# A change to a kernel

A Trainium2 kernel in raw Bass. Each change is traced through the code before it is run; then its result is given, and at the end why.

## The inputs

From the reference program:

~~~python
kernel_name = 'mk_flamingo_gated_d1_seqx_r8_2be15c'
~~~

The reference program's inputs, by name, type and shape:

~~~text
x: float32 [8, 128, 128]
ctx_1024: float32 [8, 128, 128]
g_xattn: float32 [1]
g_ffn: float32 [1]
L0_xattn_Wq: float32 [128, 128]
L0_xattn_bq: float32 [128]
L0_xattn_Wkv: float32 [128, 256]
L0_xattn_bkv: float32 [256]
L0_xattn_Wout: float32 [128, 128]
L0_xattn_bout: float32 [128]
L0_ffn_Wg: float32 [8, 128]
L0_ffn_W1: float32 [8, 512, 128]
L0_ffn_b1: float32 [8, 512]
L0_ffn_Wo: float32 [128, 256]
L0_ffn_bo: float32 [128]
~~~

## The kernel

This version passes the check below. Parts that the changes do not touch are left out, as marked.

~~~python
import concourse.bass as bass
from concourse import mybir
from contextlib import ExitStack
def flamingo_gated_block(nc, x, ctx_in, g_xattn, g_ffn, Wq, bq, Wkv, bkv, Wout, bout, Wg, W1, b1, Wo, bo, out):
    fp32, fp32r, u32 = mybir.dt.float32, mybir.dt.float32r, mybir.dt.uint32
    ALU, ACT, AX = mybir.AluOpType, mybir.ActivationFunctionType, mybir.AxisListType
    T, P, D = x.shape
    NH = 16
    HD = D // NH
    NG = 4
    HG = NH // NG
    GP = P // NG
    SCALE = float(HD) ** -0.5
    NE, H2, _ = W1.shape
    NC = H2 // P
    HH = H2 // 2
    PH = HH // NC
    LN_EPS, TOP_EPS = 1e-5, 1e-9
    T0 = 2
    RB = 4
    PAIRS = NE // 2
    GL = NE - 1
    es = ExitStack()
    with es:
        def sb(name, shape, dt=fp32):
            return es.enter_context(nc.sbuf_tensor(name, shape, dt))
        def sem(name):
            return es.enter_context(nc.semaphore(name))
# ... lines 29 to 56 left out
        wgT = sb("wgT", [D, NE])
# ... lines 58 to 84 left out
        xn2T = sb("xn2T", [D, 2, P])
        x_hi = sb("x_hi", [D, T, P], fp32r)
        x_lo = sb("x_lo", [D, T, P], fp32r)
        lg = sb("lg", [P, T, NE])
        lmax = sb("lmax", [P, RB])
        lsub = sb("lsub", [P, RB, NE])
        pe8 = sb("pe8", [P, RB, NE])
# ... lines 92 to 106 left out
        w_hi = sb("w_hi", [D, NE, H2], fp32r)
        w_lo = sb("w_lo", [D, NE, H2], fp32r)
        sig = sb("sig", [P, 3, 2, HH])
        gl = sb("gl", [P, GL, HH])
        gacc = sb("gacc", [P, 2, HH])
        gsum = sb("gsum", [P, 2, HH])
        gb = sb("gb", [P, HH])
# ... lines 114 to 116 left out
        ps = es.enter_context(nc.psum_tensor("ps", [P, 8, 512], fp32))
        MXB, SCB, PVB, AB, WB, OB = 0, 2, 4, 5, 6, 7
# ... lines 119 to 125 left out
        (s_setup, s_AT, s_AP, s_MX, s_mT, s_SC, s_PV, s_OT, s_aT, s_OP, s_XT, s_RT, s_WT, s_FF, s_GT, s_WO) = [
            sem(n) for n in ("s_setup", "s_AT", "s_AP", "s_MX", "s_mT", "s_SC", "s_PV", "s_OT", "s_aT", "s_OP",
                             "s_XT", "s_RT", "s_WT", "s_FF", "s_GT", "s_WO")]
        (a_tanh, a_setup, a_xc, a_hi, a_exp, a_o, a_aT, a_xT, a_lg, a_re, a_wh, a_sum, a_sig, a_gT) = [
            sem(n) for n in ("a_tanh", "a_setup", "a_xc", "a_hi", "a_exp", "a_o", "a_aT", "a_xT", "a_lg", "a_re",
                             "a_wh", "a_sum", "a_sig", "a_gT")]
        (v_chain, v_masks, v_idle, v_wqk, v_bout, v_var, v_xres, v_xn, v_qk, v_v, v_lo, v_max, v_mm, v_at, v_x1, v_var2, v_xn2,
         v_x2, v_route, v_comb, v_b1, v_wo, v_wl, v_woT, v_ones, v_g, v_gs, v_y) = [
            sem(n) for n in ("v_chain", "v_masks", "v_idle", "v_wqk", "v_bout", "v_var", "v_xres", "v_xn", "v_qk", "v_v", "v_lo",
                             "v_max", "v_mm", "v_at", "v_x1", "v_var2", "v_xn2", "v_x2", "v_route", "v_comb",
                             "v_b1", "v_wo", "v_wl", "v_woT", "v_ones", "v_g", "v_gs", "v_y")]
        (p_zero, p_ident, p_const, p_iota, p_rstd, p_km, p_qh, p_ql, p_rstd2, p_wa, p_acc, p_res, p_x1) = [
            sem(n) for n in ("p_zero", "p_ident", "p_const", "p_iota", "p_rstd", "p_km", "p_qh", "p_ql", "p_rstd2", "p_wa",
                             "p_acc", "p_res", "p_x1")]
        block = es.enter_context(nc.Block())
        def bc(ap, n):
            return ap.unsqueeze(2).to_broadcast([ap.shape[0], ap.shape[1], n])
        def rep(ap, n):
            return ap.unsqueeze(1).to_broadcast([ap.shape[0], n, ap.shape[1]])
        def on(t):
            return 0 <= t < T
        BUSY = (5, 1, 3, 2, 1, 3, 5, 4, 3)
        EARLY = 7
        ROUTE = {EARLY + 1: (2, 3), EARLY + 2: (4, 5), EARLY + 3: (6,), EARLY + 4: (7,), EARLY + 5: (8,),
                 EARLY + 6: (9, 10), EARLY + 7: (11,)}
        ROUTE_STAGES = 12
        steps = range(-2, T + 2)
        @block.sync
        def _(sp):
            xt = x.rearrange("t p d -> p t d")
            w1t = W1.rearrange("e (p c) d -> p e (c d)", c=NC)
            sp.dma_start(xs[:, 0:T0], xt[:, 0:T0]).then_inc(d_x[0], 16)
            sp.dma_start(wq[:, :], Wq).then_inc(d_wq, 16)
            sp.dma_start(bvb[:, :], bkv.partition_broadcast(P)).then_inc(d_bv, 16)
# ... lines 160 to 162 left out
            sp.dma_start(cs[:, T0:T], ctx_in.rearrange("t p d -> p t d")[:, T0:T]).then_inc(d_c[1], 16)
            sp.dma_start(b1s[:, :, :], b1.rearrange("e (p c) -> p e c", c=NC)).then_inc(d_b1, 16)
            sp.dma_start(wout[:, :], Wout).then_inc(d_wout, 16)
            sp.dma_start(bob[:, :], bo.partition_broadcast(P)).then_inc(d_bo, 16)
# ... lines 167 to 176 left out
        def _(pool):
# ... lines 178 to 194 left out
            def biased_w1(e):
                pool.wait_ge(v_b1, e + 1)
                w = w1[:, e, :].rearrange("p (c d) -> p c d", c=NC)
                nc.gpsimd.tensor_tensor(w, w, bc(w1b[:, e, :], D), ALU.add).then_inc(p_wa, 1)
            def masked(t):
                hm = bc(head_mask[:, :], P)
# ... lines 201 to 205 left out
                nc.gpsimd.tensor_tensor(k_hi_m[:, t % 2], rep(qk_hi[:, t % 3, 1, :].bitcast(fp32), HG), hm,
                                        ALU.mult).then_inc(p_km, 1)
                if t >= 3:
                    pool.wait_ge(s_SC, NG * (t - 2))
                nc.gpsimd.tensor_tensor(q_hi_m[:, t % 3], rep(qk_hi[:, t % 3, 0, :].bitcast(fp32), HG), hm,
                                        ALU.mult).then_inc(p_qh, 1)
                pool.wait_ge(v_lo, t + 1)
                nc.gpsimd.tensor_tensor(q_lo_m[:, t % 3], rep(qk_lo[:, t % 3, 0, :].bitcast(fp32), HG), hm,
                                        ALU.mult).then_inc(p_ql, 1)
                if t == 0:
                    pool.wait_ge(v_var, 2)
                    nc.gpsimd.tensor_tensor(rstd[:, T0:T], var_eps[:, T0:T], half_pow[:, T0:T],
                                            ALU.pow).then_inc(p_rstd, 1)
            def bias_residual(b):
                t = RB * b
                pool.wait_ge(v_route, ROUTE_STAGES * (b + 1))
                if b:
                    pool.wait_ge(p_res, 2 * b)
                nc.gpsimd.tensor_tensor(bo_share[:, :, :], rep(bob_t[:, :], RB), bc(scomb[:, t:t + RB], D),
                                        ALU.mult).then_inc(p_res, 1)
                pool.wait_ge(p_res, 2 * b + 1)
                nc.gpsimd.tensor_tensor(x1[:, t:t + RB, :], x1[:, t:t + RB, :], bo_share[:, :, :],
                                        ALU.add).then_inc(p_res, 1)
            for i in steps:
                if on(i + 2):
# ... lines 231 to 233 left out
                if i == -1:
                    pool.wait_ge(v_bout, 1)
                    nc.gpsimd.tensor_tensor(x1[:, :, :], xs[:, :, :], rep(boutb[:, :], T), ALU.add).then_inc(p_x1, 1)
                if i == T:
                    bias_residual(0)
# ... lines 239 to 243 left out
            for t in range(T):
                if t == RB:
                    bias_residual(1)
                for e in range(1, NE - 2):
                    pool.wait_ge(v_g, NE * t + e + 1)
                    if e > 1:
                        pool.wait_ge(p_acc, (NE - 3) * t + e - 1)
                    nc.gpsimd.tensor_tensor(gacc[:, t % 2, :], gacc[:, t % 2, :], gl[:, e % GL, :],
                                            ALU.add).then_inc(p_acc, 1)
        @block.scalar
        def _(act):
            ct = ctx_in.rearrange("t p d -> p t d")
            act.dma_start(cs[:, 0:T0], ct[:, 0:T0]).then_inc(d_c[0], 16)
            act.dma_start(wkv[:, :], Wkv).then_inc(d_wkv, 16)
            act.dma_start(bqk[:, 0:1], bq.unsqueeze(1)).then_inc(d_bqk, 16)
            act.dma_start(bqk[:, 1:3], bkv.rearrange("(d two) -> d two", two=2)).then_inc(d_bqk, 16)
            act.wait_ge(d_g, 32)
            nc.scalar.activation(tanh_g[:, :], gates[:, :], ACT.Tanh).then_inc(a_tanh, 1)
            def row_sum(e, c):
                if c == 0:
                    act.wait_ge(d_w1[e // 2], 16)
                if e >= 1 or c >= 1:
                    act.wait_ge(a_sum, NC * e + c)
                nc.scalar.activation(w_copy[:, :], w1[:, e, D * c:D * (c + 1)], ACT.Copy,
                                     accum_out=wsum[:, e, c:c + 1]).then_inc(a_sum, 1)
            def exp(t, g):
                act.wait_ge(s_SC, NG * t + g + 1)
                if t >= 2:
                    act.wait_ge(s_PV, NG * (t - 2) + g + 1)
                nc.scalar.activation(probs[:, t % 2, g, :], ps[:, SCB + g % 2, :], ACT.Exp).then_inc(a_exp, 1)
            def logits_out(t):
                act.wait_ge(s_RT, t + 1)
                nc.scalar.copy(lg[:, t, :], ps[:, OB, 0:NE]).then_inc(a_lg, 1)
            def router_exp(b):
                act.wait_ge(v_route, ROUTE_STAGES * b + 2)
                nc.scalar.activation(pe8[:, :, :], lsub[:, :, :], ACT.Exp).then_inc(a_re, 1)
            def sigmoid(n):
                act.wait_ge(s_FF, n + 1)
                if n >= 3:
                    act.wait_ge(v_g, 2 * (n - 2))
                b = 2 * (n % 3)
                nc.scalar.activation(
                    sig[:, n % 3, :, :].rearrange("p e (c h) -> p e c h", c=NC),
                    ps[:, b:b + 2, :].rearrange("p e (c h) -> p e c h", c=NC)[:, :, :, PH:P],
                    ACT.Sigmoid).then_inc(a_sig, 1)
            def hidden_out(t):
                act.wait_ge(s_GT, t + 1)
                if t >= 2:
                    act.wait_ge(s_WO, t - 1)
                nc.scalar.copy(gT[:, t % 2, :, :], ps[:, 6, 0:2 * P]).then_inc(a_gT, 1)
            for i in steps:
                if on(i + 2):
                    t = i + 2
                    act.wait_ge(s_AT, t + 1)
                    if t >= 2:
                        act.wait_ge(s_AP, t - 1)
                    nc.scalar.copy(xcT[:, t % 2, :], ps[:, AB, 0:2 * P]).then_inc(a_xc, 1)
                if on(i - 1):
                    t = i - 1
                    act.wait_ge(s_PV, NG * (t + 1))
                    if t >= 2:
                        act.wait_ge(s_OT, t - 1)
                    nc.scalar.copy(o_sb[:, t % 2, :, :], ps[:, PVB, :]).then_inc(a_o, 1)
                if 3 <= i < T + 1:
                    logits_out(i - 3)
# ... lines 309 to 315 left out
                if on(i + 2):
                    t = i + 2
                    act.wait_ge(v_qk, t + 1)
                    if t >= 3:
                        act.wait_ge(s_SC, NG * (t - 2))
                        act.wait_ge(p_ql, t - 2)
                    nc.scalar.copy(qk_hi[:, t % 3, :, :], qk[:, t % 2, :, :]).then_inc(a_hi, 1)
                if i > -2 and on(i + 2):
                    row_sum(i + 2, 1)
                if on(i):
                    act.wait_ge(s_WT, i + 1)
                    nc.scalar.copy(w_hi[:, i, :], ps[:, WB, :]).then_inc(a_wh, 1)
                if i == T:
                    sigmoid(1)
                    sigmoid(2)
                if on(i - 1):
                    t = i - 1
                    act.wait_ge(s_aT, t + 1)
                    if t >= 2:
                        act.wait_ge(s_OP, t - 1)
                    nc.scalar.copy(attT[:, t % 2, :], ps[:, OB, 0:P]).then_inc(a_aT, 1)
                if on(i):
                    exp(i, 2)
# ... lines 339 to 346 left out
                if i == -2:
                    for c in range(NC):
                        row_sum(0, c)
                if i == T:
                    sigmoid(3)
                    sigmoid(4)
                if on(i - 2):
                    t = i - 2
                    act.wait_ge(s_XT, t + 1)
                    if t >= 2:
                        act.wait_ge(s_RT, t - 1)
                        act.wait_ge(v_x2, t - 1)
                    nc.scalar.copy(xn2T[:, t % 2, :], ps[:, OB, 0:P]).then_inc(a_xT, 1)
                if i >= T:
                    sigmoid(5 + i - T)
                    logits_out(i - 2)
                if i == T + 1:
                    hidden_out(0)
            for n in range(EARLY, T * PAIRS):
                sigmoid(n)
                if n % PAIRS == 2:
                    hidden_out(n // PAIRS - 1)
                if n == EARLY:
                    router_exp(1)
            hidden_out(T - 1)
        @block.vector
        def _(dve):
            chain = [0]
            def link(ins):
                chain[0] += 1
                ins.then_inc(v_chain, 1)
                dve.wait_ge(v_chain, chain[0])
            def statistics(n, tiles):
                dve.wait_ge(d_x[n], 16)
                for t in tiles:
                    last = nc.vector.bn_stats(stats[:, t, :], xs[:, t, :])
                link(last)
                for t in tiles:
                    last = nc.vector.bn_aggr(mv[:, t, :], stats[:, t, :])
                link(last)
                nc.vector.tensor_scalar(var_eps[:, tiles[0]:tiles[-1] + 1], mv[:, tiles[0]:tiles[-1] + 1, 1],
                                        LN_EPS, None, ALU.add).then_inc(v_var, 1)
            nc.vector.memset(idle[:, :], 0.0).then_inc(v_idle, 1)
            statistics(0, range(0, T0))
# ... lines 391 to 393 left out
            nc.vector.tensor_reduce(row_mask[:, :], ident[:, :].rearrange("p (g c) -> p c g", g=NG)[:, 0:HG, :],
                                    AX.X, ALU.add).then_inc(v_masks, 1)
            link(nc.vector.tensor_reduce(group_mask[:, :], ident[:, :].rearrange("p (g c) -> p g c", g=NG),
                                         AX.X, ALU.add))
            nc.vector.tensor_copy(ones_r[:, :, :], bc(group_mask[:, :], P)).then_inc(v_ones, 1)
            def bias_shares(e):
                dve.wait_ge(a_sum, NC * (e + 1))
                if e == 0:
                    dve.wait_ge(d_b1, 16)
                link(nc.vector.tensor_tensor(w1b[:, e, :], b1s[:, e, :], wsum[:, e, :], ALU.subtract))
                nc.vector.tensor_scalar(w1b[:, e, :], w1b[:, e, :], 1.0 / D, None, ALU.mult).then_inc(v_b1, 1)
            def normalized(t):
                if t in (0, T0):
                    dve.wait_ge(p_rstd, 1 + (t == T0))
                if t >= 3:
                    dve.wait_ge(s_AT, t - 2)
                nc.vector.tensor_scalar(xn[:, t % 3, :], xs[:, t, :], mv[:, t, 0:1], rstd[:, t:t + 1],
                                        ALU.subtract, ALU.mult).then_inc(v_xn, 1)
            def maxima(t, g):
                dve.wait_ge(s_MX, NG * t + g + 1)
                if g == 0 and t >= 2:
                    dve.wait_ge(s_mT, t - 1)
                if g == 0 and t == 0:
                    dve.wait_ge(p_const, 4)
                nc.vector.tensor_reduce(neg_max[:, t % 2, GP * g:GP * g + HG],
                                        ps[:, MXB + g % 2, :].rearrange("p (r j) -> p r j", r=HG),
                                        AX.X, ALU.max, negate=True).then_inc(v_max, 1)
            def route(b, stages):
                t0 = RB * b
                L = lg[:, t0:t0 + RB, :]
                for k in stages:
                    if k > 0:
                        dve.wait_ge(v_route, ROUTE_STAGES * b + k)
                    if k == 0:
                        dve.wait_ge(a_lg, t0 + RB)
                        last = nc.vector.tensor_reduce(lmax[:, :], L, AX.X, ALU.max)
                    elif k == 1:
                        last = nc.vector.tensor_tensor(lsub[:, :, :], L, bc(lmax[:, :], NE), ALU.subtract)
                    elif k == 2:
                        dve.wait_ge(a_re, b + 1)
                        last = nc.vector.tensor_reduce(psum8[:, :], pe8[:, :, :], AX.X, ALU.add)
                    elif k == 3:
                        last = nc.vector.reciprocal(prec8[:, :], psum8[:, :])
                    elif k == 4:
                        last = nc.vector.tensor_tensor(pr8[:, :, :], pe8[:, :, :], bc(prec8[:, :], NE), ALU.mult)
                    elif k == 5:
                        for n in range(RB):
                            last = nc.vector.max(top8[:, n, :], pr8[:, n, :])
                    elif k == 6:
                        for n in range(RB):
                            nc.vector.max_index(idx8[:, n, :], top8[:, n, :], pr8[:, n, :])
                        last = nc.vector.tensor_tensor(s2[:, :], top8[:, :, 0], top8[:, :, 1], ALU.add)
                    elif k == 7:
                        nc.vector.tensor_copy(idxf[:, :, :], idx8[:, :, 0:2])
                        last = nc.vector.tensor_scalar(s2[:, :], s2[:, :], TOP_EPS, None, ALU.add)
                    elif k == 8:
                        if b == 0:
                            dve.wait_ge(p_iota, NE)
                        for n in range(2):
                            nc.vector.tensor_tensor(eq8[:, n, :, :], rep(iota8[:, :], RB), bc(idxf[:, :, n], NE),
                                                    ALU.is_equal)
                        last = nc.vector.reciprocal(r2[:, :], s2[:, :])
                    elif k == 9:
                        last = nc.vector.tensor_tensor(w2[:, :, :], top8[:, :, 0:2], bc(r2[:, :], 2), ALU.mult)
                    elif k == 10:
                        nc.vector.tensor_tensor(scomb[:, t0:t0 + RB], w2[:, :, 0], w2[:, :, 1], ALU.add)
                        for n in range(2):
                            last = nc.vector.tensor_tensor(eq8[:, n, :, :], eq8[:, n, :, :], bc(w2[:, :, n], NE),
                                                           ALU.mult)
                    else:
                        last = nc.vector.tensor_tensor(comb[:, t0:t0 + RB, :], eq8[:, 0, :, :], eq8[:, 1, :, :],
                                                       ALU.add)
                    last.then_inc(v_route, 1)
            def gated(n):
                t = n // PAIRS
                if n in (0, RB * PAIRS):
                    dve.wait_ge(v_route, ROUTE_STAGES * (n // (RB * PAIRS) + 1))
                dve.wait_ge(a_sig, n + 1)
                for e in (2 * (n % PAIRS), 2 * (n % PAIRS) + 1):
                    if e == 0:
                        dst = gacc[:, t % 2, :]
                        if t >= 2:
                            dve.wait_ge(v_gs, t - 1)
                    else:
                        dst = gl[:, e % GL, :]
                        if t >= 1 and e < NE - 2:
                            dve.wait_ge(p_acc, (NE - 3) * (t - 1) + e)
                    h4 = ps[:, 2 * (n % 3) + e % 2, :].rearrange("p (c h) -> p c h", c=NC)
                    nc.vector.scalar_tensor_tensor(
                        dst.rearrange("p (c h) -> p c h", c=NC), h4[:, :, 0:PH], comb[:, t, e:e + 1],
                        sig[:, n % 3, e % 2, :].rearrange("p (c h) -> p c h", c=NC),
                        ALU.mult, ALU.mult).then_inc(v_g, 1)
            def experts_sum(t):
                dve.wait_ge(v_g, NE * (t + 1))
                link(nc.vector.tensor_tensor(gb[:, :], gl[:, (NE - 2) % GL, :], gl[:, (NE - 1) % GL, :], ALU.add))
                dve.wait_ge(p_acc, (NE - 3) * (t + 1))
                if t >= 2:
                    dve.wait_ge(s_GT, t - 1)
                nc.vector.tensor_tensor(gsum[:, t % 2, :], gb[:, :], gacc[:, t % 2, :], ALU.add).then_inc(v_gs, 1)
            def result(t):
                if t % RB == 0:
                    dve.wait_ge(p_res, 2 * (t // RB + 1))
                dve.wait_ge(s_WO, t + 1)
                if t >= 2:
                    dve.wait_ge(d_out[t % 2], 16 * (t // 2))
                nc.vector.tensor_tensor(y[:, t % 2, :], ps[:, 7, 0:D], x1[:, t, :], ALU.add).then_inc(v_y, 1)
            normalized(0)
            normalized(1)
            dve.wait_ge(d_wq, 16)
            nc.vector.tensor_scalar(wqk[:, 0, :], wq[:, :], SCALE, None, ALU.mult)
            dve.wait_ge(d_wkv, 16)
            kv = wkv[:, :].rearrange("p (d two) -> p two d", two=2)
            nc.vector.tensor_copy(wqk[:, 1, :], kv[:, 0, :])
            nc.vector.tensor_copy(wv[:, :], kv[:, 1, :]).then_inc(v_wqk, 1)
            dve.wait_ge(d_bqk, 32)
            link(nc.vector.tensor_scalar(bqk[:, 0:1], bqk[:, 0:1], SCALE, None, ALU.mult))
            for i in steps:
                if i == 1:
                    dve.wait_ge(s_setup, 1)
                    nc.vector.tensor_copy(woT[:, :, :], ps[:, OB, 0:2 * P].rearrange("p (k d) -> p k d", k=2))
                    nc.vector.tensor_copy(wgT[:, :], ps[:, OB, 2 * P:2 * P + NE]).then_inc(v_woT, 1)
                if on(i + 1):
                    maxima(i + 1, 0)
                    maxima(i + 1, 1)
                if on(i - 1):
                    t = i - 1
                    dve.wait_ge(s_OT, t + 1)
                    o = ps[:, OB, :].rearrange("p (h c) -> p h c", c=GP)
                    if t >= 2:
                        dve.wait_ge(s_aT, t - 1)
                    link(nc.vector.reciprocal(rden[:, :], o[:, :, HD]))
                    nc.vector.tensor_tensor(att[:, t % 2, :].rearrange("p (h c) -> p h c", c=HD), o[:, :, 0:HD],
                                            bc(rden[:, :], HD), ALU.mult).then_inc(v_at, 1)
                if i == T - 2:
                    route(0, range(0, 2))
                if i == T - 1:
                    route(0, range(2, 8))
                if i == T:
                    gated(0)
                    gated(1)
                if on(i + 2):
                    t = i + 2
                    dve.wait_ge(s_AP, t + 1)
                    nc.vector.tensor_tensor(qk[:, t % 2, :, :], ps[:, AB, 0:2 * P].rearrange("p (k d) -> p k d", k=2),
                                            bc(bqk[:, 0:2], P), ALU.add).then_inc(v_qk, 1)
                    if t == 0:
                        dve.wait_ge(d_bv, 16)
                        dve.wait_ge(p_const, 5)
                    if t >= 3:
                        dve.wait_ge(s_PV, NG * (t - 2))
                    nc.vector.tensor_tensor(v_pad[:, t % 3, :, 0:HD],
                                            ps[:, AB, 2 * P:3 * P].rearrange("p (h c) -> p h c", c=HD),
                                            bvb[:, :].rearrange("p (h c two) -> p h c two", c=HD, two=2)[:, :, :, 1],
                                            ALU.add).then_inc(v_v, 1)
                if on(i + 1):
                    maxima(i + 1, 2)
                if i == 0:
                    dve.wait_ge(d_wout, 16)
                    nc.vector.tensor_scalar(wout_t[:, :], wout[:, :], tanh_g[:, 0:1], None, ALU.mult)
                    dve.wait_ge(d_bo, 16)
                    nc.vector.tensor_scalar(bob_t[:, :], bob[:, :], tanh_g[:, 1:2], None, ALU.mult).then_inc(v_xres, 1)
                    dve.wait_ge(d_wo, 16)
                    nc.vector.tensor_scalar(wo_t[:, :].rearrange("d (c p) -> d c p", c=NC),
                                            wo[:, :].rearrange("d (p c) -> d c p", c=NC),
                                            tanh_g[:, 1:2], None, ALU.mult).then_inc(v_wo, 1)
                if on(i + 2):
                    t = i + 2
# ... lines 561 to 576 left out
                if on(i - 1):
                    t = i - 1
                    dve.wait_ge(s_OP, t + 1)
                    if t == 0:
                        dve.wait_ge(p_x1, 1)
                    ins = nc.vector.tensor_tensor(x1[:, t, :], ps[:, OB, 0:D], x1[:, t, :], ALU.add)
                    ins.then_inc(v_x1, 1)
                    dve.wait_ge(v_x1, t + 1)
                    link(nc.vector.bn_stats(stats2[:, t % 2, :], x1[:, t, :]))
                    link(nc.vector.bn_aggr(mv2[:, t % 2, :], stats2[:, t % 2, :]))
                    nc.vector.tensor_scalar(var2[:, t % 2:t % 2 + 1], mv2[:, t % 2, 1:2], LN_EPS, None,
                                            ALU.add).then_inc(v_var2, 1)
                if i == T - 1:
                    route(0, range(8, ROUTE_STAGES))
                if i == T:
                    gated(2)
                if on(i + 1):
                    t = i + 1
                    dve.wait_ge(s_mT, t + 1)
                    if t >= 2:
                        dve.wait_ge(s_SC, NG * (t - 1))
                    nc.vector.tensor_tensor(max_m[:, t % 2, :, :], rep(ps[:, WB, 0:P], HG), bc(row_mask[:, :], P),
                                            ALU.mult).then_inc(v_mm, 1)
                if i == -1:
                    normalized(2)
                    dve.wait_ge(a_tanh, 1)
                    dve.wait_ge(d_bout, 16)
                    nc.vector.tensor_scalar(boutb[:, :], boutb[:, :], tanh_g[:, 0:1], None,
                                            ALU.mult).then_inc(v_bout, 1)
                if on(i + 4) and i > -2:
                    normalized(i + 4)
                if on(i - 1):
                    t = i - 1
                    dve.wait_ge(p_rstd2, t + 1)
                    if t >= 2:
                        dve.wait_ge(s_XT, t - 1)
                    nc.vector.tensor_scalar(xn2[:, t % 2, :], x1[:, t, :], mv2[:, t % 2, 0:1],
                                            rstd2[:, t % 2:t % 2 + 1], ALU.subtract, ALU.mult).then_inc(v_xn2, 1)
                if i == T:
                    gated(3)
                if on(i - 2):
                    t = i - 2
                    dve.wait_ge(a_xT, t + 1)
                    link(nc.vector.tensor_scalar(x_hi[:, t, :], xn2T[:, t % 2, :], 1.0, None, ALU.add))
                    nc.vector.scalar_tensor_tensor(x_lo[:, t, :], xn2T[:, t % 2, :], 1.0,
                                                   x_hi[:, t, :].bitcast(fp32), ALU.add,
                                                   ALU.subtract).then_inc(v_x2, 1)
                if i == T:
                    gated(4)
                    experts_sum(0)
                    gated(5)
                if i == T + 1:
                    gated(6)
                    route(1, range(0, 2))
            for n in range(EARLY, T * PAIRS):
                gated(n)
                if n in ROUTE:
                    route(1, ROUTE[n])
# ... lines 635 to 641 left out
        def _(pe):
            mm = nc.tensor.matmul
            def max_scores(t, g):
                n = NG * t + g
                if g == 0:
                    pe.wait_ge(p_km, t + 1)
                    if t == 0:
                        pe.wait_ge(v_ones, 1)
                if n >= 2:
                    pe.wait_ge(v_max, n - 1)
                r = slice(GP * g, GP * (g + 1))
                mm(ps[:, MXB + g % 2, :], qk_hi[r, t % 3, 0, :], k_hi_m[r, t % 2, :, :], start=True,
                   stop=True).then_inc(s_MX, 1)
            def scores(t, g):
                n = NG * t + g
# ... lines 657 to 661 left out
                o = ps[:, SCB + g % 2, :]
                mm(o, qk_hi[r, t % 3, 1, :], q_hi_m[r, t % 3, :, :], start=True, stop=False)
                mm(o, qk_hi[r, t % 3, 1, :], q_lo_m[r, t % 3, :, :], start=False, stop=False)
                mm(o, qk_lo[r, t % 3, 1, :], q_hi_m[r, t % 3, :, :], start=False, stop=False)
                if g == 0:
                    pe.wait_ge(v_mm, t + 1)
                mm(o, ones_r[:, g, :], max_m[:, t % 2, :, :], start=False, stop=True).then_inc(s_SC, 1)
            def weighted(t, g):
                pe.wait_ge(a_exp, NG * t + g + 1)
                if g == 0 and t >= 1:
                    pe.wait_ge(a_o, t)
                for r in range(HG):
                    last = mm(ps[GP * r:GP * (r + 1), PVB, P * g:P * (g + 1)], v_pad[:, t % 3, HG * g + r, :],
                              probs[:, t % 2, g, P * r:P * (r + 1)], start=True, stop=True)
                last.then_inc(s_PV, 1)
            def logits(t):
                pe.wait_ge(a_xT, t + 1)
                mm(ps[:, OB, 0:NE], xn2T[:, t % 2, :], wgT[:, :], start=True, stop=True).then_inc(s_RT, 1)
            def experts(n):
                t, j = n // PAIRS, n % PAIRS
                if j == 0:
                    pe.wait_ge(v_x2, t + 1)
                if n == 0:
                    pe.wait_ge(v_max, NG * T)
                if n == 1:
                    pe.wait_ge(a_exp, NG * T)
                if n == 2:
                    pe.wait_ge(a_o, T)
                if n >= 3:
                    pe.wait_ge(v_g, 2 * (n - 2))
                if t == 0:
                    pe.wait_ge(v_wl, 2 * j + 2)
                for e in (2 * j, 2 * j + 1):
                    o = ps[:, 2 * (n % 3) + e % 2, :]
                    mm(o, x_hi[:, t, :], w_hi[:, e, :], start=True, stop=False)
                    mm(o, x_hi[:, t, :], w_lo[:, e, :], start=False, stop=False)
                    last = mm(o, x_lo[:, t, :], w_hi[:, e, :], start=False, stop=True)
                last.then_inc(s_FF, 1)
            def down(t):
                pe.wait_ge(a_gT, t + 1)
                if t == 0:
                    pe.wait_ge(a_lg, T)
                else:
                    pe.wait_ge(v_y, t)
                for k in range(2):
                    last = mm(ps[:, 7, 0:D], gT[:, t % 2, k, :], woT[:, k, :], start=(k == 0), stop=(k == 1))
                last.then_inc(s_WO, 1)
            def turn(t):
                pe.wait_ge(v_gs, t + 1)
                if t >= 1:
                    pe.wait_ge(a_gT, t)
                for k in range(2):
                    last = nc.tensor.transpose(ps[:, 6, P * k:P * (k + 1)], gsum[:, t % 2, P * k:P * (k + 1)],
                                               ident[:, :])
                last.then_inc(s_GT, 1)
            def keep_busy(n):
                for _ in range(n):
                    mm(ps[:, OB, :], idle[:, 0:P], idle[:, :], start=True, stop=True)
            pe.wait_ge(v_idle, 1)
            keep_busy(BUSY[0])
            pe.wait_ge(p_ident, 1)
            for i in steps:
# ... lines 724 to 747 left out
                if on(i - 1):
# ... lines 749 to 752 left out
                    if t >= 2:
                        pe.wait_ge(a_lg, t - 1)
                    for g in range(NG):
                        last = nc.tensor.transpose(ps[:, OB, P * g:P * (g + 1)], o_sb[:, t % 2, g, :], ident[:, :])
                    last.then_inc(s_OT, 1)
                if i == T:
                    experts(2)
# ... lines 760 to 762 left out
                if on(i + 2):
# ... lines 764 to 769 left out
                    mm(ps[:, AB, P:2 * P], wqk[:, 1, :], cT, start=True, stop=True)
                    mm(ps[:, AB, 2 * P:3 * P], cT, wv[:, :], start=True, stop=True).then_inc(s_AP, 1)
                    if t < 2:
                        keep_busy(BUSY[2 + 2 * t])
                if on(i + 1):
                    max_scores(i + 1, 2)
                if on(i):
                    pe.wait_ge(p_wa, i + 1)
                    pe.wait_ge(v_mm, i + 1)
                    for c in range(NC):
                        last = nc.tensor.transpose(ps[:, WB, P * c:P * (c + 1)],
                                                   w1[:, i, D * c:D * (c + 1)], ident[:, :])
                    last.then_inc(s_WT, 1)
                if on(i - 1):
                    t = i - 1
                    pe.wait_ge(v_at, t + 1)
                    nc.tensor.transpose(ps[:, OB, 0:P], att[:, t % 2, :], ident[:, :]).then_inc(s_aT, 1)
                if i == T:
                    experts(3)
# ... lines 789 to 795 left out
                if on(i - 1):
                    t = i - 1
                    pe.wait_ge(a_aT, t + 1)
                    if t == 0:
                        pe.wait_ge(v_xres, 1)
                    mm(ps[:, OB, 0:D], attT[:, t % 2, :], wout_t[:, :], start=True, stop=True).then_inc(s_OP, 1)
                if i == -1:
                    keep_busy(BUSY[7])
                if on(i):
                    scores(i, 3)
                    weighted(i, 2)
                if i == T - 1:
                    experts(0)
                if on(i - 2):
                    t = i - 2
                    if i == T:
                        experts(4)
                    if on(i - 1):
                        pe.wait_ge(v_x1, i)
                    if t >= 1:
                        pe.wait_ge(a_lg, t)
                    pe.wait_ge(v_xn2, t + 1)
                    nc.tensor.transpose(ps[:, OB, 0:P], xn2[:, t % 2, :], ident[:, :]).then_inc(s_XT, 1)
                if on(i + 1):
                    t = i + 1
                    pe.wait_ge(v_max, NG * (t + 1))
                    if t >= 1:
                        pe.wait_ge(v_wl, t)
                    nc.tensor.transpose(ps[:, WB, 0:P], neg_max[:, t % 2, :], ident[:, :]).then_inc(s_mT, 1)
                if i == -1:
                    keep_busy(BUSY[8])
                if i >= T:
                    experts(5 + i - T)
                    logits(i - 2)
                if i == T + 1:
                    turn(0)
                if i == 0:
                    pe.wait_ge(v_wo, 1)
                    for k in range(2):
                        nc.tensor.transpose(ps[:, OB, k * D:(k + 1) * D], wo_t[:, k * P:(k + 1) * P], ident[:, :])
                    pe.wait_ge(d_wg, 16)
                    nc.tensor.transpose(ps[:, OB, 2 * P:2 * P + NE], wg[:, :], ident[0:NE, 0:NE]).then_inc(s_setup, 1)
            for n in range(EARLY, T * PAIRS):
                experts(n)
                if n % PAIRS == 2:
                    turn(n // PAIRS - 1)
                if n % PAIRS == 3:
                    down(n // PAIRS - 1)
            turn(T - 1)
            down(T - 1)
_INS = ["x", "ctx_1024", "g_xattn", "g_ffn", "L0_xattn_Wq", "L0_xattn_bq", "L0_xattn_Wkv", "L0_xattn_bkv",
        "L0_xattn_Wout", "L0_xattn_bout", "L0_ffn_Wg", "L0_ffn_W1", "L0_ffn_b1", "L0_ffn_Wo", "L0_ffn_bo"]
def kernel(**inputs):
# ... lines 849 to 853 left out
    for name in _INS:
        a = np.ascontiguousarray(inputs[name])
        arrays[f"in_{name}"] = a
        args.append(nc.dram_tensor(f"in_{name}", a.shape, mybir.dt.from_np(a.dtype), kind="ExternalInput").ap())
    shape = inputs["x"].shape
    out = nc.dram_tensor("out", shape, mybir.dt.float32, kind="ExternalOutput").ap()
# ... lines 860 to 863 left out
~~~

## The check

Each version is built for the chip and then run in the instruction-level simulator with its race detector on. The run must end, and the outputs must be finite and agree with the reference within bounds. A version can fail by a data race, a semaphore race, a deadlock, NaN or inf, wrong values, a read of memory that it has not written, or a refusal by the build. The simulator fills memory that was never written with NaN and refuses most reads of bytes that still belong to an earlier tile.

## Change 1, to the kernel above

~~~diff
--- before.py
+++ after.py
@@ -142,9 +142,11 @@
             return ap.unsqueeze(2).to_broadcast([ap.shape[0], ap.shape[1], n])
         def rep(ap, n):
             return ap.unsqueeze(1).to_broadcast([ap.shape[0], n, ap.shape[1]])
+        def logits_bank(t):
+            return OB if t < T - 2 else WB
         def on(t):
             return 0 <= t < T
-        BUSY = (5, 1, 3, 2, 1, 3, 5, 4, 3)
+        BUSY = (9, 1, 3, 2, 1, 3, 5, 4, 3)
         EARLY = 7
         ROUTE = {EARLY + 1: (2, 3), EARLY + 2: (4, 5), EARLY + 3: (6,), EARLY + 4: (7,), EARLY + 5: (8,),
                  EARLY + 6: (9, 10), EARLY + 7: (11,)}
@@ -273,19 +275,20 @@
                 nc.scalar.activation(probs[:, t % 2, g, :], ps[:, SCB + g % 2, :], ACT.Exp).then_inc(a_exp, 1)
             def logits_out(t):
                 act.wait_ge(s_RT, t + 1)
-                nc.scalar.copy(lg[:, t, :], ps[:, OB, 0:NE]).then_inc(a_lg, 1)
+                nc.scalar.copy(lg[:, t, :], ps[:, logits_bank(t), 0:NE]).then_inc(a_lg, 1)
             def router_exp(b):
                 act.wait_ge(v_route, ROUTE_STAGES * b + 2)
-                nc.scalar.activation(pe8[:, :, :], lsub[:, :, :], ACT.Exp).then_inc(a_re, 1)
+                nc.scalar.activation(pe8[:, :, :], lsub[:, :, :], ACT.Sigmoid if b else ACT.Exp).then_inc(a_re, 1)
             def sigmoid(n):
-                act.wait_ge(s_FF, n + 1)
                 if n >= 3:
                     act.wait_ge(v_g, 2 * (n - 2))
-                b = 2 * (n % 3)
-                nc.scalar.activation(
-                    sig[:, n % 3, :, :].rearrange("p e (c h) -> p e c h", c=NC),
-                    ps[:, b:b + 2, :].rearrange("p e (c h) -> p e c h", c=NC)[:, :, :, PH:P],
-                    ACT.Sigmoid).then_inc(a_sig, 1)
+                for e in ((0, 2),) if n < T * PAIRS - 1 else ((0, 1), (1, 2)):
+                    act.wait_ge(s_FF, 2 * n + e[1])
+                    b = 2 * (n % 3)
+                    nc.scalar.activation(
+                        sig[:, n % 3, e[0]:e[1], :].rearrange("p e (c h) -> p e c h", c=NC),
+                        ps[:, b + e[0]:b + e[1], :].rearrange("p e (c h) -> p e c h", c=NC)[:, :, :, PH:P],
+                        ACT.Sigmoid).then_inc(a_sig, 1)
             def hidden_out(t):
                 act.wait_ge(s_GT, t + 1)
                 if t >= 2:
@@ -357,10 +360,12 @@
                         act.wait_ge(s_RT, t - 1)
                         act.wait_ge(v_x2, t - 1)
                     nc.scalar.copy(xn2T[:, t % 2, :], ps[:, OB, 0:P]).then_inc(a_xT, 1)
-                if i >= T:
-                    sigmoid(5 + i - T)
-                    logits_out(i - 2)
+                if i == T:
+                    sigmoid(5)
                 if i == T + 1:
+                    logits_out(T - 2)
+                    sigmoid(6)
+                    logits_out(T - 1)
                     hidden_out(0)
             for n in range(EARLY, T * PAIRS):
                 sigmoid(n)
@@ -431,6 +436,10 @@
                         last = nc.vector.tensor_tensor(lsub[:, :, :], L, bc(lmax[:, :], NE), ALU.subtract)
                     elif k == 2:
                         dve.wait_ge(a_re, b + 1)
+                        if b:
+                            link(nc.vector.tensor_scalar(lsub[:, :, :], pe8[:, :, :], -1.0, 1.0, ALU.mult, ALU.add))
+                            link(nc.vector.reciprocal(lsub[:, :, :], lsub[:, :, :]))
+                            link(nc.vector.tensor_tensor(pe8[:, :, :], pe8[:, :, :], lsub[:, :, :], ALU.mult))
                         last = nc.vector.tensor_reduce(psum8[:, :], pe8[:, :, :], AX.X, ALU.add)
                     elif k == 3:
                         last = nc.vector.reciprocal(prec8[:, :], psum8[:, :])
@@ -470,6 +479,11 @@
                     dve.wait_ge(v_route, ROUTE_STAGES * (n // (RB * PAIRS) + 1))
                 dve.wait_ge(a_sig, n + 1)
                 for e in (2 * (n % PAIRS), 2 * (n % PAIRS) + 1):
+                    if n == T * PAIRS - 1 and e == NE - 1:
+                        dve.wait_ge(v_g, NE * T - 1)
+                        dve.wait_ge(p_acc, (NE - 3) * T)
+                        link(nc.vector.tensor_tensor(gb[:, :], gl[:, (NE - 2) % GL, :], gacc[:, t % 2, :], ALU.add))
+                        dve.wait_ge(a_sig, n + 2)
                     if e == 0:
                         dst = gacc[:, t % 2, :]
                         if t >= 2:
@@ -484,12 +498,15 @@
                         sig[:, n % 3, e % 2, :].rearrange("p (c h) -> p c h", c=NC),
                         ALU.mult, ALU.mult).then_inc(v_g, 1)
             def experts_sum(t):
+                rest = gl[:, (NE - 1) % GL, :]
                 dve.wait_ge(v_g, NE * (t + 1))
-                link(nc.vector.tensor_tensor(gb[:, :], gl[:, (NE - 2) % GL, :], gl[:, (NE - 1) % GL, :], ALU.add))
-                dve.wait_ge(p_acc, (NE - 3) * (t + 1))
+                if t < T - 1:
+                    link(nc.vector.tensor_tensor(gb[:, :], gl[:, (NE - 2) % GL, :], rest, ALU.add))
+                    dve.wait_ge(p_acc, (NE - 3) * (t + 1))
+                    rest = gacc[:, t % 2, :]
                 if t >= 2:
                     dve.wait_ge(s_GT, t - 1)
-                nc.vector.tensor_tensor(gsum[:, t % 2, :], gb[:, :], gacc[:, t % 2, :], ALU.add).then_inc(v_gs, 1)
+                nc.vector.tensor_tensor(gsum[:, t % 2, :], gb[:, :], rest, ALU.add).then_inc(v_gs, 1)
             def result(t):
                 if t % RB == 0:
                     dve.wait_ge(p_res, 2 * (t // RB + 1))
@@ -531,6 +548,7 @@
                 if i == T:
                     gated(0)
                     gated(1)
+                    gated(2)
                 if on(i + 2):
                     t = i + 2
                     dve.wait_ge(s_AP, t + 1)
@@ -588,8 +606,6 @@
                                             ALU.add).then_inc(v_var2, 1)
                 if i == T - 1:
                     route(0, range(8, ROUTE_STAGES))
-                if i == T:
-                    gated(2)
                 if on(i + 1):
                     t = i + 1
                     dve.wait_ge(s_mT, t + 1)
@@ -605,6 +621,8 @@
                                             ALU.mult).then_inc(v_bout, 1)
                 if on(i + 4) and i > -2:
                     normalized(i + 4)
+                if i == T:
+                    gated(3)
                 if on(i - 1):
                     t = i - 1
                     dve.wait_ge(p_rstd2, t + 1)
@@ -612,8 +630,6 @@
                         dve.wait_ge(s_XT, t - 1)
                     nc.vector.tensor_scalar(xn2[:, t % 2, :], x1[:, t, :], mv2[:, t % 2, 0:1],
                                             rstd2[:, t % 2:t % 2 + 1], ALU.subtract, ALU.mult).then_inc(v_xn2, 1)
-                if i == T:
-                    gated(3)
                 if on(i - 2):
                     t = i - 2
                     dve.wait_ge(a_xT, t + 1)
@@ -676,7 +692,9 @@
                 last.then_inc(s_PV, 1)
             def logits(t):
                 pe.wait_ge(a_xT, t + 1)
-                mm(ps[:, OB, 0:NE], xn2T[:, t % 2, :], wgT[:, :], start=True, stop=True).then_inc(s_RT, 1)
+                if t >= 1:
+                    pe.wait_ge(a_lg, t)
+                mm(ps[:, logits_bank(t), 0:NE], xn2T[:, t % 2, :], wgT[:, :], start=True, stop=True).then_inc(s_RT, 1)
             def experts(n):
                 t, j = n // PAIRS, n % PAIRS
                 if j == 0:
@@ -695,20 +713,19 @@
                     o = ps[:, 2 * (n % 3) + e % 2, :]
                     mm(o, x_hi[:, t, :], w_hi[:, e, :], start=True, stop=False)
                     mm(o, x_hi[:, t, :], w_lo[:, e, :], start=False, stop=False)
-                    last = mm(o, x_lo[:, t, :], w_hi[:, e, :], start=False, stop=True)
-                last.then_inc(s_FF, 1)
+                    mm(o, x_lo[:, t, :], w_hi[:, e, :], start=False, stop=True).then_inc(s_FF, 1)
             def down(t):
                 pe.wait_ge(a_gT, t + 1)
-                if t == 0:
-                    pe.wait_ge(a_lg, T)
-                else:
+                if t >= 1:
                     pe.wait_ge(v_y, t)
                 for k in range(2):
                     last = mm(ps[:, 7, 0:D], gT[:, t % 2, k, :], woT[:, k, :], start=(k == 0), stop=(k == 1))
                 last.then_inc(s_WO, 1)
             def turn(t):
                 pe.wait_ge(v_gs, t + 1)
-                if t >= 1:
+                if t == 0:
+                    pe.wait_ge(a_lg, T)
+                else:
                     pe.wait_ge(a_gT, t)
                 for k in range(2):
                     last = nc.tensor.transpose(ps[:, 6, P * k:P * (k + 1)], gsum[:, t % 2, P * k:P * (k + 1)],
@@ -812,7 +829,9 @@
                         experts(4)
                     if on(i - 1):
                         pe.wait_ge(v_x1, i)
-                    if t >= 1:
+                    if t == T - 1:
+                        pe.wait_ge(a_xT, t)
+                    elif t >= 1:
                         pe.wait_ge(a_lg, t)
                     pe.wait_ge(v_xn2, t + 1)
                     nc.tensor.transpose(ps[:, OB, 0:P], xn2[:, t % 2, :], ident[:, :]).then_inc(s_XT, 1)
@@ -824,9 +843,12 @@
                     nc.tensor.transpose(ps[:, WB, 0:P], neg_max[:, t % 2, :], ident[:, :]).then_inc(s_mT, 1)
                 if i == -1:
                     keep_busy(BUSY[8])
-                if i >= T:
-                    experts(5 + i - T)
-                    logits(i - 2)
+                if i == T:
+                    experts(5)
+                if i == T + 1:
+                    logits(T - 2)
+                    experts(6)
+                    logits(T - 1)
                 if i == T + 1:
                     turn(0)
                 if i == 0:
~~~

### Trace

1. Diff in order.
- `logits_bank(t)` is new: OB (bank 7) below T-2, WB (bank 6) after. `BUSY[0]` goes 5 to 9.
- `logits_out` reads the chosen bank.
- `router_exp(1)` uses Sigmoid into `pe8`.
- `sigmoid(n)` waits `s_FF` 2n+2. The last n is split in two, giving two `a_sig` increments.
- ACT tail: `logits_out(6)` moves to step T+1, before `sigmoid(6)`.
- Route stage 2 gains three linked ops on `pe8`/`lsub`.
- `gated(31)` forms `gb` early; `experts_sum(T-1)` changes.
- DVE: `gated(2)` and `gated(3)` move earlier.
- PE: `logits` gains an `a_lg` wait and a bank choice; `s_FF` counts per expert; `down(0)` loses `a_lg`, `turn(0)` gains it.
- PE: the xn2 transpose of t=7 waits `a_xT` instead of `a_lg`; `logits(6)` moves to T+1.

2. Sizes. RB=4 with two route batches gives T=8. NE=8, PAIRS=4, GL=7, NC=4, HH=256, so n runs 0..31.

3. `BUSY[0]`=9. These matmuls write OB before any other use, after `v_idle` 1, each `start=True`. Only time is added.

4. `s_FF` counts. `experts(n)` ends at 2n+2, with 2n+1 after its first expert. Sigmoid n=0 waits 2, n=7 waits 16, n=30 waits 62, and n=31 waits 63 then 64. The total is 64. No other printed wait on `s_FF` exists.

5. Is the split of n=31 safe? 31%3=1, so the banks are 2 and 3. The first sigmoid reads bank 2 after 63 while PE may write bank 3, a different bank. `a_sig` becomes 32, and DVE reads bank 2 for e=6 while ACT may read bank 3. For e=7, DVE waits `a_sig` n+2 = 33 and then reads bank 3. Nobody shares a bank at one time. The sig slot was released by `v_g` 58, i.e. `gated(28)`.

6. Is the last sum complete? At e=7, `v_g` 63 covers the e=6 write into gl[6]. `p_acc` 40 = 5*8 covers e=1..5 of t=7; Pool needs at most `v_g` 56+5+1=62 for it, already given by n=30, so no cycle. `gb` = gl[6] + gacc[1]. e=7 writes gl[0], and `experts_sum(7)` waits `v_g` 64, then gsum = gb + gl[0]. All eight experts enter once.

7. Could `gb` be overwritten before `experts_sum(6)` reads it? Its call site is left out. PE issues `turn(6)`, which needs `v_gs` 7, before `experts(31)`, and `gated(31)` needs `experts(31)`; hence that sum is issued earlier. The `v_g` 63 wait is on a later DVE instruction, and the Trainium skill's TensorE page calls the DVE queue strict FIFO; its VectorE page has the next op held until the pipe empties unless unheld, while the 63 wait covers completion of an op behind the gb read. gl[0] has the same reader and the same cover.

8. Router algebra. `lsub` = l - max <= 0, s = sigmoid, 1 - s is in [0.5, 1]. s/(1-s) = exp(lsub). The max gives 0.5/0.5 = 1. There is no division by zero, and ranking holds to rounding. `a_re` 2 means ACT has finished reading `lsub`, so DVE may overwrite it. Every new op is a `link`, so each read follows its completed write, including the reduce. `link` is defined in the same block. All operands are SBUF fp32 with equal shapes.

9. Logits in WB. `logits(6)` at i=9 writes bank 6. Prior bank-6 content is the W1 transpose of i=7, read by the `w_hi` copy and by the lo op. The lo code is left out, but `experts(3)` at i=8 waits `v_wl` 8, which by the name and by the `v_wl` wait before each mT transpose from t=1 on marks that bank as read. The neg_max transpose ended at i=6 with its DVE read covered by `v_mm` 8, waited by PE at i=7. `logits(7)` waits `a_lg` 7 before reusing the bank. `turn(0)` writes bank 6 after `a_lg` 8.

10. OB without the old waits. At i=8 the xn2 transpose of t=6 waits `v_x1` 8 and `a_lg` 6, so logits(5) is out of OB. At i=9, t=7 waits `a_xT` 7, the reader of t=6. No other OB write lies between, since `logits(6)` no longer goes there. `down(0)` writes bank 7: its last reader is the `a_xT` 8 copy, and PE waited `a_xT` 8 in `logits(7)`. Dropping `a_lg` there is covered.

11. xn2T slots. ACT writes slot 1 for t=7 after `s_RT` 6, the logits(5) read. logits(6) reads slot 0, which has no later writer. This does not need the moved `logits(6)`.

12. New wait in early `logits(t)`: `a_lg` t. `logits(5)` at i=8 needs 5, given by `logits_out(4)` at ACT i=7. For t=1 the need is 1, from i=3. The PE call line is left out; `logits_out` at i=t+3 fixes its match.

13. Deadlock at i=8. DVE runs gated(0..2), which need `a_sig` 3. ACT issues sigmoid(1), sigmoid(2) before the attT copy, and PE issues `experts(2)` after the `s_OT` transposes and before the att transpose. `v_at` 8 precedes gated(0) on DVE. `experts(2)` needs `a_o` 8 and `v_wl` 6, both earlier. `gated(3)` needs sigmoid(3), after the attT copy; `experts(3)` needs `v_g` 2 and precedes the OP matmul. `experts(4)` needs `v_g` 4, and the OB wait `v_x1` 8 follows on a DVE op before gated(3). `experts(5)` needs `v_g` 6. `v_xn2` 8 is wanted only at i=9. No loop.

14. i=9. PE: XT(7), logits(6), experts(6), logits(7), turn(0). ACT: xT(7), logits_out(6), sigmoid(6), logits_out(7), hidden_out(0). `sigmoid(6)` and `experts(6)` need `v_g` 8, given at i=8. DVE does x_hi(7), gated(6), then route(1) on `a_lg` 8. `turn(0)` needs `v_gs` 1 from i=8. The orders match.

15. Weighing. The riskiest new access is `logits(6)` into WB, closed by `pe.wait_ge(v_wl, 2 * j + 2)` at n=3, whose producer is unseen. Next is the split `a_sig`, closed by `dve.wait_ge(a_sig, n + 2)`. No fault found; the forecast is a pass.

Verdict before the run: it passes the check (chance of passing: 90 in 100).

### Result

The version passed the check.

## Why change 1 passed

A near version failed with a data race:

~~~text
PsumBankConflict: PSUM bank conflict (core 0): Activation READ(ps) and the earlier PE WRITE(ps) both use PSUM bank 7, partitions 0-31, and nothing orders them: the earlier instruction is PE instruction #501 and engine Activation is only synchronized with PE instructions through #500.
Prior Instruction I-2242 :  PE Matmult wait:S[a_lg]>=6 out=[dt.float32@ps_set+3712:[[4096, 128], [1, 8]]] in=[dt.float32@wgT_set:[[8, 128], [1, 8]], dt.float32@xn2T_set:[[256, 128], [1, 128]]] start_tensor_calc=True stop_tensor_calc=True tile_size=(128, 128) tile_position=(0, 0)  update:S[s_RT]++1
[cut]
~~~

From that version to this one:

~~~diff
--- before.py
+++ after.py
@@ -143,4 +143,6 @@
         def rep(ap, n):
             return ap.unsqueeze(1).to_broadcast([ap.shape[0], n, ap.shape[1]])
+        def logits_bank(t):
+            return OB if t < T - 2 else WB
         def on(t):
             return 0 <= t < T
@@ -274,5 +276,5 @@
             def logits_out(t):
                 act.wait_ge(s_RT, t + 1)
-                nc.scalar.copy(lg[:, t, :], ps[:, OB, P:P + NE]).then_inc(a_lg, 1)
+                nc.scalar.copy(lg[:, t, :], ps[:, logits_bank(t), 0:NE]).then_inc(a_lg, 1)
             def router_exp(b):
                 act.wait_ge(v_route, ROUTE_STAGES * b + 2)
@@ -693,5 +695,5 @@
                 if t >= 1:
                     pe.wait_ge(a_lg, t)
-                mm(ps[:, OB, P:P + NE], xn2T[:, t % 2, :], wgT[:, :], start=True, stop=True).then_inc(s_RT, 1)
+                mm(ps[:, logits_bank(t), 0:NE], xn2T[:, t % 2, :], wgT[:, :], start=True, stop=True).then_inc(s_RT, 1)
             def experts(n):
                 t, j = n // PAIRS, n % PAIRS
@@ -715,7 +717,5 @@
             def down(t):
                 pe.wait_ge(a_gT, t + 1)
-                if t == 0:
-                    pe.wait_ge(a_lg, T)
-                else:
+                if t >= 1:
                     pe.wait_ge(v_y, t)
                 for k in range(2):
@@ -724,5 +724,7 @@
             def turn(t):
                 pe.wait_ge(v_gs, t + 1)
-                if t >= 1:
+                if t == 0:
+                    pe.wait_ge(a_lg, T)
+                else:
                     pe.wait_ge(a_gT, t)
                 for k in range(2):
@@ -828,6 +830,8 @@
                     if on(i - 1):
                         pe.wait_ge(v_x1, i)
-                    if t >= 1:
+                    if t == T - 1:
                         pe.wait_ge(a_xT, t)
+                    elif t >= 1:
+                        pe.wait_ge(a_lg, t)
                     pe.wait_ge(v_xn2, t + 1)
                     nc.tensor.transpose(ps[:, OB, 0:P], xn2[:, t % 2, :], ident[:, :]).then_inc(s_XT, 1)
~~~

The deciding place is step T+1 = 9 on PE. There the transpose for t=7 writes bank 7 and increments `s_XT` to 8, and `logits(6)` follows at once. ACT then reads bank 7 in `nc.scalar.copy(xn2T[:, t % 2, :], ps[:, OB, 0:P])`. `logits(6)` waits only `a_xT` 7 and `a_lg` 6, both reached before that copy, so no wait holds it behind `a_xT` 8.

`return OB if t < T - 2 else WB` keeps this right: for t=6 the matmul writes bank 6, so the copy has bank 7 to itself. `logits(7)` waits `a_xT` 8 and `a_lg` 7, and also uses bank 6.

The near version wrote `ps[:, OB, P:P + NE]`. The message prints `wait:S[a_lg]>=6` and offset 3712 = 7*512 + 128, which is `logits(6)`. The Activation reader is not named; likely it is the t=7 copy, ordered by `s_XT` through #500 while the matmul is #501.

Columns 128 to 135 and 0 to 127 are disjoint, yet the message objects by bank and partitions. The Trainium skill's PSUM page agrees: different engines on one bank and quadrant collide even at disjoint columns. A chip run of either version is not run.

The trace in hindsight. The forecast was right. Step 10 came nearest the deciding fact with "No other OB write lies between, since `logits(6)` no longer goes there", but used it for the wait before the t=7 transpose. It did not pair `logits(6)` with the ACT copy that signals `a_xT` 8. Step 14 listed both orders without joining them, and step 15 ranked bank 6 as the main risk. Steps 7, 9 and 12 rested partly on left-out lines: the call of `experts_sum(6)`, the lo op behind `v_wl`, and the early `logits` call. The simulator pass settles those doubts for the simulator only.

To carry over. When a matmul is moved directly behind a transpose whose result another engine copies from PSUM, check that it waits for that copy, that the copy waits for it, or that it writes another bank or quadrant; separate columns of one bank alone do not suffice.
